# A change to a kernel

A Trainium2 kernel in raw Bass. Each change is traced through the code before it is run; then its result is given, and at the end why.

## The inputs

The reference program's inputs, by name, type and shape:

~~~text
x: float32 [4, 256, 256]
ctx_2048: float32 [4, 256, 256]
pos_BxS2: int32 [4, 256]
itok_BxS_4096_4607: int32 [4, 256]
L0_attn_wq: float32 [256, 256]
L0_attn_wk: float32 [256, 256]
L0_attn_wv: float32 [256, 256]
L0_attn_wo: float32 [256, 256]
L0_attn_fq1_w: float32 [16, 16]
L0_attn_fq1_b: float32 [16]
L0_attn_fq2_w: float32 [16, 16]
L0_attn_fq2_b: float32 [16]
L0_attn_fk1_w: float32 [16, 16]
L0_attn_fk1_b: float32 [16]
L0_attn_fk2_w: float32 [16, 16]
L0_attn_fk2_b: float32 [16]
L0_attn_norm_w: float32 [16]
L0_xattn_Wq: float32 [2048, 256]
L0_xattn_Wk: float32 [512, 256]
L0_xattn_Wv: float32 [512, 256]
L0_xattn_Wo: float32 [256, 2048]
L0_xattn_q_norm_w: float32 [128]
L0_xattn_k_norm_w: float32 [128]
L0_ffn_w_fc: float32 [640, 256]
L0_ffn_w_proj: float32 [256, 640]
L1_attn_in_proj_weight: float32 [1024, 256]
L1_attn_conv1d_weight: float32 [512, 4]
L1_attn_x_proj_weight: float32 [160, 512]
L1_attn_dt_proj_weight: float32 [512, 128]
L1_attn_dt_proj_bias: float32 [512]
L1_attn_A_log: float32 [512, 16]
L1_attn_D: float32 [512]
L1_attn_out_proj_weight: float32 [256, 512]
L1_xattn_Wq: float32 [256, 256]
L1_xattn_Wk: float32 [256, 256]
L1_xattn_Wv: float32 [256, 256]
L1_ffn_W_gate: float32 [16, 256]
L1_ffn_W_qkv: float32 [768, 256]
L2_attn_w_qkv: float32 [768, 256]
L2_attn_b_qkv: float32 [768]
L2_attn_w_out: float32 [256, 256]
L2_attn_b_out: float32 [256]
L2_xattn_Wq: float32 [256, 256]
L2_xattn_bq: float32 [256]
L2_xattn_Wkv: float32 [256, 512]
L2_xattn_bkv: float32 [512]
L2_xattn_Wp: float32 [256, 256]
L2_xattn_bp: float32 [256]
L2_ffn_router_w: float32 [8, 256]
L2_ffn_wg: float32 [8, 256, 256]
L2_ffn_wu: float32 [8, 256, 256]
L2_ffn_wd: float32 [8, 256, 256]
L3_attn_W_rvk: float32 [768, 256]
L3_attn_W_out: float32 [256, 256]
L3_attn_time_decay: float32 [256]
L3_attn_time_first: float32 [256]
L3_xattn_Wi: float32 [768, 16]
L3_xattn_bi: float32 [16]
L3_xattn_Wf: float32 [768, 16]
L3_xattn_bf: float32 [16]
L3_xattn_ln_scale: float32 [256]
L3_ffn_w_gate_up: float32 [2048, 256]
L3_ffn_w_down: float32 [256, 1024]
~~~

## The kernel

This version passes the check below. Parts that the changes do not touch are left out, as marked.

~~~python
from contextlib import ExitStack, contextmanager
import numpy as np
import concourse.bass as bass
from concourse import mybir
P = 128
B, S, D = 4, 256, 256
TOK = B * S
NT = TOK // P
F32 = mybir.dt.float32
BF16 = mybir.dt.bfloat16
I32 = mybir.dt.int32
ALU = mybir.AluOpType
# ... lines 13 to 22 left out
def rows(v):
    v = np.asarray(v).reshape(1, -1)
    return np.broadcast_to(v, (P, v.shape[1]))
def cols(v):
    return np.asarray(v).reshape(-1, P).T
def block_diag(w, n):
    out = np.zeros((P, P), w.dtype)
# ... lines 30 to 32 left out
def few(w, parts=P):
    out = np.zeros((parts, w.shape[1]), w.dtype)
    out[:w.shape[0]] = w
    return out
def pack_weights(a):
    T = lambda n: channel_rows(np.ascontiguousarray(a[n].T))
    n16 = lambda n: cols(np.tile(a[n], 16))
    L = {}
    L["L0_attn"] = dict(
# ... lines 42 to 44 left out
        fb=np.concatenate([n16("L0_attn_fq1_b")[:, :1], n16("L0_attn_fq2_b")[:, :1],
                           n16("L0_attn_fk1_b")[:, :1], n16("L0_attn_fk2_b")[:, :1]], 1),
        norm=rows(np.tile(a["L0_attn_norm_w"], 16)))
# ... lines 48 to 57 left out
    kv = np.concatenate([a["L1_xattn_Wk"], a["L1_xattn_Wv"]], 0).reshape(256, 2, 256)
    L["L1_xattn"] = dict(wq=T("L1_xattn_Wq"), wk=channel_rows(np.ascontiguousarray(kv[:, 0].T)),
                         wv=channel_rows(np.ascontiguousarray(kv[:, 1].T)))
# ... lines 61 to 70 left out
        L["L2_ffn"][n] = w.transpose(2, 0, 1).reshape(2, P, 8, 256).transpose(1, 2, 0, 3).reshape(P, -1)
    L["L3_attn"] = dict(rvk=T("L3_attn_W_rvk"), wout=T("L3_attn_W_out"),
                        td=cols(a["L3_attn_time_decay"]), tf=cols(a["L3_attn_time_first"]))
    L["L3_xattn"] = dict(wi=channel_rows(a["L3_xattn_Wi"]), wf=channel_rows(a["L3_xattn_Wf"]),
                         bi=few(a["L3_xattn_bi"].reshape(16, 1)), bf=few(a["L3_xattn_bf"].reshape(16, 1)),
                         ln=rows(a["L3_xattn_ln_scale"]))
    L["L3_ffn"] = dict(gu=T("L3_ffn_w_gate_up"), dn=T("L3_ffn_w_down"))
    return L
def shape_constants():
    p, j = np.arange(P)[:, None], np.arange(P)[None, :]
    f = np.float32
    inv_freq = (f(1.0) / np.power(f(10000.0), np.arange(0, P, 2, dtype=f) / f(P))).astype(f)
    return dict(
        ident=(p == j).astype(f),
# ... lines 85 to 91 stand in the diff
def pack(parts):
    at, n = {}, 0
    for k, v in parts.items():
        at[k] = (n, v.shape[1])
        n += v.shape[1]
    return np.ascontiguousarray(np.concatenate(list(parts.values()), 1).astype(np.float32, copy=False)), at
class Count:
    def __init__(self, eng, sem):
        self.eng, self.sem, self.n = eng, sem, 0
    def __call__(self, ins):
        self.n += 1
        ins.then_inc(self.sem, 1)
        self.eng.wait_ge(self.sem, self.n)
class Core:
    count = 0
def places(g, ctx):
    def sb(name, shape, dtype=F32):
        g.count += 1
        return ctx.enter_context(g.nc.sbuf_tensor(f"{name}_{g.count}", shape, dtype))
# ... lines 111 to 115 left out
def stage(g, names):
    nc = g.nc
    with ExitStack() as ctx:
        sems = [ctx.enter_context(nc.semaphore(n)) for n in names.split()]
        with nc.Block() as block:
            yield (block, *sems)
        for s in sems:
            nc.gpsimd.sem_clear(s)
        nc.all_engine_barrier()
def bcast(ap, n):
    return ap.unsqueeze(len(ap.shape)).to_broadcast([*ap.shape, n])
def mid(ap, n):
    return ap.unsqueeze(1).to_broadcast([ap.shape[0], n, *ap.shape[1:]])
def dense(g, jobs, name="dense"):
    nc = g.nc
    NB = 6
    with ExitStack() as ctx:
        sb, pb = places(g, ctx)
        ps = [pb(f"{name}_ps{i}", [P, 512]) for i in range(NB)]
        with stage(g, f"{name}_product {name}_stored_even {name}_stored_odd") as (
                block, product, stored_even, stored_odd):
            stored = (stored_even, stored_odd)
            @block.tensor
            def _(pe):
                for i, (pairs, m, n, _) in enumerate(jobs):
                    if i >= NB:
                        pe.wait_ge(stored[i % 2], (i - NB) // 2 + 1)
                    for k, (lhs, rhs) in enumerate(pairs):
                        if rhs is g.ident:
# ... lines 145 to 161 left out
def put(g, dst, bias=None, scale=None):
    def store(e, ps):
        src = ps
        if len(dst.shape) == 3:
            src = ps.rearrange("p (a b) -> p a b", a=dst.shape[1])
        if e is g.nc.scalar:
            return e.activation(dst, src, ACT.Identity, bias=0.0 if bias is None else bias,
# ... lines 169 to 177 left out
def channel_jobs(g, w, src, kt, m_tiles, store_of, tokens=TOK, m=P):
# ... lines 179 to 192 left out
def transpose_jobs(g, src, dst, tiles=NT, ct=2, ident=None, store_of=None):
# ... lines 194 to 200 left out
def layer_norm(g, weights=None, out=None):
    nc = g.nc
    Y, X, XT = g.Y, g.X, g.XT
    with ExitStack() as ctx:
        sb, pb = places(g, ctx)
# ... lines 206 to 208 left out
        with stage(g, "ln_var ln_std ln_chain ln_x ln_turned") as (
                block, var_ready, std_ready, chain_sem, x_ready, turned):
            @block.vector
            def _(dve):
                link = Count(dve, chain_sem)
# ... lines 214 to 222 left out
                for t in range(NT):
                    nc.vector.tensor_scalar(X[:, t, :], Y[:, t, :], mv[:, t, 0:1], mv[:, t, 1:2],
                                            ALU.subtract, ALU.mult).then_inc(x_ready, 1)
# ... lines 226 to 252 left out
def load(g, a):
    nc = g.nc
    with stage(g, "first_in") as (block, first_in):
        @block.sync
        def _(sp):
            sp.dma_start(g.XT[:], a["xT"]).then_inc(first_in, 16)
            sp.dma_start(g.CT[:], a["ctxT"]).then_inc(first_in, 16)
# ... lines 260 to 268 left out
def causal_core(g, q, kT, v, width, o, gates=None):
    nc = g.nc
    U = B * 16
    G = U // 4
    with ExitStack() as ctx:
        sb, pb = places(g, ctx)
# ... lines 275 to 280 left out
        if gates is not None:
            parts, at = gates
            pm = [pb(f"cc_m{i}", [P, 384]) for i in range(2)]
            E = [sb(f"cc_e{i}", [P, 384]) for i in range(3)]
        with stage(g, "cc_zeroed cc_q_masked cc_scored cc_exp cc_weighted cc_used cc_out_stored cc_out_turned "
# ... lines 286 to 295 left out
            def scores(u):
                b, h = u // 16, u % 16
                if u >= 3:
                    nc.tensor.wait_ge(weighted, u - 2)
# ... lines 300 to 314 left out
            def outputs(i):
                b, c = i // 4, i % 4
                nc.tensor.wait_ge(weighted, 4 * i + 4)
                if i == 0:
                    nc.tensor.wait_ge(zeroed, 2)
# ... lines 320 to 345 left out
            def store_out(i):
# ... lines 347 to 349 left out
                nc.scalar.copy(ob[i % 2][:, :], po[i % 2][:, :]).then_inc(out_stored, 1)
            @block.scalar
            def _(act):
                for u in range(U + 3):
                    b, h = u // 16, u % 16
                    if gates is not None and u < U:
                        act.wait_ge(scored, u + 1)
                        if u >= 3:
                            act.wait_ge(weighted, u - 2)
# ... lines 359 to 368 left out
            def _(dve):
                for i in range(2):
                    nc.vector.memset(po[i][:, :], 0.0).then_inc(zeroed, 1)
                for u in range(U + 6):
                    if u < U:
# ... lines 374 to 379 left out
                        nc.vector.tensor_tensor(w[u % 8][:], sc[u % 3][:, 0:384].rearrange("p (a b) -> p a b", a=3),
                                                g.keep3 if gates is None else
                                                E[u % 3][:, :].rearrange("p (a b) -> p a b", a=3),
                                                ALU.mult).then_inc(weighted, 1)
# ... lines 384 to 389 left out
        sb, pb = places(g, ctx)
# ... lines 391 to 418 left out
def out_residual(g, src, w, kt, bias=None, scale=None, tiles=range(NT)):
    nc = g.nc
    with ExitStack() as ctx:
        sb, pb = places(g, ctx)
        ps = [pb(f"res_ps{i}", [P, 256]) for i in range(4)]
        with stage(g, "res_product res_summed res_chain") as (block, product, summed, chain):
            @block.tensor
            def _(pe):
                for i, t in enumerate(tiles):
                    if i >= 4:
                        pe.wait_ge(summed, i - 3)
# ... lines 430 to 434 left out
            def _(dve):
                for i, t in enumerate(tiles):
                    dve.wait_ge(product, i + 1)
                    nc.vector.scalar_tensor_tensor(g.Y[:, t, :], ps[i % 4][:, :], 1.0 if scale is None else scale,
                                                   g.X[:, t, :], ALU.mult, ALU.add).then_inc(summed, 1)
                if bias is not None:
                    dve.wait_ge(summed, len(tiles))
# ... lines 442 to 446 left out
        sb, pb = places(g, ctx)
# ... lines 448 to 472 left out
def feature_products(g, W, q0, q1, k0, k1, kT, fb):
    nc = g.nc
    with ExitStack() as ctx:
        sb, pb = places(g, ctx)
        ps = [pb(f"fp_ps{i}", [P, 512]) for i in range(4)]
        with stage(g, "fp_product fp_multiplied") as (block, product, multiplied):
            @block.tensor
            def _(pe):
                for i in range(8):
                    if i >= 4:
                        pe.wait_ge(multiplied, i - 3)
                    src, w = ((q0, W("fq2")), (k0, W("fk2")))[i // 4]
# ... lines 485 to 487 left out
            def _(dve):
                for i in range(8):
                    dve.wait_ge(product, i + 1)
                    a, dst, bc = ((q1, q1, 1), (k1, kT, 3))[i // 4]
# ... lines 492 to 495 left out
def rope_tables(g, c, r):
# ... lines 497 to 502 left out
    with ExitStack() as ctx:
        sb, pb = places(g, ctx)
        pi, pf = sb("rope_pi", [P, 16], I32), sb("rope_pf", [P, 16])
        f, n = (sb(f"rope_{x}", [P, 16, 64]) for x in "fn")
        with stage(g, "rope_in rope_angles rope_sines rope_chain") as (block, pos_in, angles, sines, chain):
# ... lines 508 to 512 left out
            def _(dve):
# ... lines 514 to 524 left out
                nc.vector.tensor_scalar(c[:], c[:], -1.0, np.pi / 2, ALU.mult, ALU.add).then_inc(angles, 1)
# ... lines 526 to 533 left out
        sb, pb = places(g, ctx)
# ... lines 535 to 537 left out
def gqa(g, W, cos, sin):
# ... lines 539 to 542 left out
    N, U = 16 * B, 16 * B
    SCALE = 128 ** -0.5
    with ExitStack() as ctx:
        sb, pb = places(g, ctx)
# ... lines 547 to 549 left out
        po, py = pb("gq_o", [P, 256]), pb("gq_y", [P, 2, 256])
# ... lines 551 to 580 left out
        with stage(g, "gq_proj gq_copied gq_weighted gq_sine gq_cosine gq_squared gq_reduced gq_rotated gq_mean "
# ... lines 582 to 586 left out
            def project(n):
# ... lines 588 to 590 left out
                if j < 8:
                    kt = j % 4
                    src, t, w = (g.CT, g.XT)[kt // 2], 2 * b + kt % 2, wk if j < 4 else wv
                else:
                    src, t, w = g.XT, 2 * b + j % 2, wq[:, :, (j - 8) // 2 * 512:(j - 8) // 2 * 512 + 512]
# ... lines 596 to 628 left out
            def outputs(c):
# ... lines 630 to 632 left out
                if c >= 1:
                    nc.tensor.wait_ge(stored, c)
# ... lines 635 to 638 left out
            def project_out(c):
                b, u = c // 16, c % 16
                nc.tensor.wait_ge(stored, c + 1)
# ... lines 642 to 664 left out
            def _(pool):
                for n in range(N):
# ... lines 667 to 673 left out
                    nc.gpsimd.tensor_tensor(heads(xw[r % 2]), heads(x[r % 2]), mid(kn if kt is not None else qn, 4),
                                            ALU.mult).then_inc(weighted, 1)
                    pool.wait_ge(weighted, r + 1)
# ... lines 677 to 682 left out
            def copy_item(n):
                b, j = n // 16, n % 16
                nc.scalar.wait_ge(proj, n + 1)
                if is_roped(n):
                    r = roped(n)[1]
                    if r >= 2:
                        nc.scalar.wait_ge(weighted, r - 1)
# ... lines 690 to 695 left out
                nc.scalar.copy(dst, pj[:, :]).then_inc(copied, 1)
# ... lines 697 to 702 left out
            def store_item(n):
# ... lines 704 to 713 left out
                nc.scalar.copy(dst, pi[:]).then_inc(item_stored, 1)
            @block.scalar
            def _(act):
                for s in range(U + LAG + 4):
# ... lines 718 to 740 left out
                    if 0 <= c - 2 < U:
# ... lines 742 to 744 left out
                        nc.scalar.copy(ot[c % 2][:, :], po[:, :]).then_inc(stored, 1)
                    if 0 <= c - 1 < U:
# ... lines 747 to 749 left out
                        nc.scalar.copy(prT[(c - 1) % 2][:, 2:4, :], pt[1][:]).then_inc(evac_a, 1)
            @block.vector
            def _(dve):
                link = Count(dve, chain)
                def rotate(n):
                    b, r, kt, t, hg = roped(n)
                    j = (kt // 2) * 8 + 2 * b + kt % 2 if kt is not None else 8 + 2 * b + t
                    dve.wait_ge(weighted, r + 1)
# ... lines 758 to 772 left out
                    nc.vector.tensor_tensor(o[:, :, 0, :], a[:, :, 0, :], s_[:, :, 1, :], ALU.subtract).then_inc(rotated, 1)
# ... lines 774 to 824 left out
def ternarize(g, items, scales, coef, name, sums=None):
# ... lines 826 to 830 left out
    with ExitStack() as ctx:
        sb, pb = places(g, ctx)
# ... lines 833 to 836 left out
        with stage(g, f"{name}_abs_s {name}_total {name}_thresh {name}_lower {name}_made {name}_chain") as (
# ... lines 838 to 857 left out
            def _(dve):
# ... lines 859 to 865 left out
                for i, (w, _, out) in enumerate(items):
                    dve.wait_ge(lower, i + 1)
                    nc.vector.scalar_tensor_tensor(out, w, up[:, i:i + 1], as_w(low[i % 2], w),
                                                   ALU.is_gt, ALU.subtract).then_inc(made, 1)
def lane_sums(g, sums, n):
    nc = g.nc
    with ExitStack() as ctx:
        sb, pb = places(g, ctx)
        w = sb("lane_w", [32, n])
        part = sb("lane_part", [32, 1])
        row = sb("lane_row", [1, 2, 16])
        ps, pall = pb("lane_ps", [1, 32]), pb("lane_all", [P, 2])
        with stage(g, "lane_in lane_summed lane_turned lane_total lane_chain lane_spread") as (
# ... lines 879 to 883 left out
            def _(dve):
                link = Count(dve, chain)
                dve.wait_ge(w_in, 16)
                nc.vector.tensor_reduce(part[:, :], w[:, :], AX.X, ALU.add, apply_absolute_value=True).then_inc(summed, 1)
# ... lines 888 to 891 left out
                nc.vector.tensor_tensor(row[:, :, 0:1], row[:, :, 0:1], row[:, :, 1:2], ALU.add).then_inc(total, 1)
                dve.wait_ge(spread, 1)
                link(nc.vector.tensor_copy(sums, pall[:, :]))
            @block.tensor
            def _(pe):
                pe.wait_ge(summed, 1)
                nc.tensor.transpose(ps[:, :], part[:, :], g.ident[0:32, 0:32]).then_inc(turned, 1)
                pe.wait_ge(total, 1)
                nc.tensor.matmul(pall[:, :], g.ones[0:1, :], row[:, :, 0], start=True, stop=True).then_inc(spread, 1)
# ... lines 901 to 904 left out
        sb, pb = places(g, ctx)
# ... lines 906 to 943 left out
def L1_attn(g, W):
    nc = g.nc
    CT, NS = 4, 16
    win, xp, dtw, wout = W("win", 2), W("xp", 4), W("dt"), W("wout", 4)
    with ExitStack() as ctx:
        sb, pb = places(g, ctx)
        xc, zs = sb("xc", [P, CT, TOK]), sb("zs", [P, CT, TOK])
        delta = sb("delta", [P, CT, TOK])
        bc = sb("bc", [2 * NS, TOK])
# ... lines 953 to 971 left out
        y = sb("y", [P, CT, TOK])
        selective_scan(g, W, delta, xc, bc, y)
        with stage(g, "gate_skip gate_done") as (block, skipped, done):
            @block.vector
            def _(dve):
                dd = W("dd")
                for m in range(CT):
                    nc.vector.scalar_tensor_tensor(y[:, m, :], xc[:, m, :], dd[:, m:m + 1], y[:, m, :],
                                                   ALU.mult, ALU.add).then_inc(skipped, 1)
                dve.wait_ge(skipped, CT)
# ... lines 982 to 984 left out
def conv_silu(g, W, xr, xc, zs):
    nc = g.nc
    cw = W("cw", 4)
    with stage(g, "conv_tap conv_gate conv_silu") as (block, tap, gated, silud):
        @block.vector
        def _(dve):
            link = Count(dve, tap)
# ... lines 992 to 1007 left out
def softplus(g, x):
    nc = g.nc
    CT = x.shape[1]
    with ExitStack() as ctx:
        sb, pb = places(g, ctx)
        e, ln = sb("sp_e", x.shape), sb("sp_ln", x.shape)
        series = [sb(f"sp_series{i}", [x.shape[0], x.shape[2]]) for i in range(2)]
        with stage(g, "sp_abs sp_exp sp_log sp_chain") as (block, absd, exped, logged, chain):
            @block.scalar
            def _(act):
                for m in range(CT):
                    act.wait_ge(absd, m + 1)
                    nc.scalar.activation(e[:, m, :], e[:, m, :], ACT.Exp, scale=-1.0).then_inc(exped, 1)
                for m in range(CT):
# ... lines 1022 to 1024 left out
            def _(dve):
                link = Count(dve, chain)
                for m in range(CT):
                    nc.vector.scalar_tensor_tensor(e[:, m, :], x[:, m, :], -1.0, x[:, m, :], ALU.mult,
                                                   ALU.max).then_inc(absd, 1)
                for m in range(CT):
                    s, em = series[m % 2][:, :], e[:, m, :]
                    dve.wait_ge(exped, m + 1)
                    link(nc.vector.tensor_scalar(s, em, -0.25, 1 / 3, ALU.mult, ALU.add))
                    link(nc.vector.scalar_tensor_tensor(s, s, 0.0, em, ALU.add, ALU.mult))
                    link(nc.vector.scalar_tensor_tensor(s, s, -0.5, em, ALU.add, ALU.mult))
                    link(nc.vector.scalar_tensor_tensor(s, s, 1.0, em, ALU.add, ALU.mult))
                    dve.wait_ge(logged, m + 1)
                    link(nc.vector.tensor_scalar(em, em, 2.0 ** -6, None, ALU.is_lt))
                    link(nc.vector.copy_predicated(ln[:, m, :], em.bitcast(I32), s))
                    link(nc.vector.scalar_tensor_tensor(x[:, m, :], x[:, m, :], 0.0, ln[:, m, :], ALU.max, ALU.add))
def selective_scan(g, W, delta, xc, bc, y):
    nc = g.nc
    CT, NS, HT = 4, 16, 512
    U = 2 * NS * CT
    with ExitStack() as ctx:
# ... lines 1046 to 1077 stand in the diff
                            last = nc.scalar.copy(y[:, c, hf * HT:hf * HT + HT], acc[c][:, :])
                        last.then_inc(stored, 1)
            @block.tensor
            def _(pe):
                def spread_rows(k):
# ... lines 1083 to 1093 stand in the diff
                        spread_rows(i // CT + 1)
                    if hf == 1 and n == 0 and m == 0:
                        pe.wait_ge(stored, 1)
                    pe.wait_ge(weighted, i + 1)
                    nc.tensor.matmul(acc[m][:, :], g.ident, hc[i % 3][:, :], start=(n == 0),
# ... lines 1099 to 1126 stand in the diff
        src = x if a == 0 else r
        copies = e.tensor_copy(slots, src.unsqueeze(2).to_broadcast([P, x.shape[1], 3, x.shape[2]]))
        if a < 2:
            link(copies)
            link(e.tensor_tensor(r, src, slots[:, :, 0, :], ALU.subtract))
    return copies
def L1_xattn(g, W):
    nc = g.nc
    with ExitStack() as ctx:
        sb, pb = places(g, ctx)
        q, k = sb("q", [P, NT, 256]), sb("k", [P, NT, 256])
        v = sb("v", [P, NT, 32, 9])
        jobs = token_jobs(g, g.XT, W("wq", 2), 2, 256, lambda t, c, n: put(g, q[:, t, :]))
        jobs += token_jobs(g, g.CT, W("wk", 2), 2, 256, lambda t, c, n: put(g, k[:, t, :]))
        jobs += token_jobs(g, g.CT, W("wv", 2), 2, 256, lambda t, c, n: put(g, v[:, t, :, 0:8]))
# ... lines 1142 to 1145 left out
def bounded_core(g, q, k, v):
    nc = g.nc
    G = B * 8
    SLOTS = 12
    KR = 8 * SLOTS
    with ExitStack() as ctx:
        sb, pb = places(g, ctx)
# ... lines 1153 to 1157 left out
        parts = [[sb(f"bc_{n}_parts{i}", [P, 64, SLOTS, 8], BF16) for n in "qk"] for i in range(2)]
        rest = [sb(f"bc_rest{i}", [P, 64, 8]) for i in range(3)]
# ... lines 1160 to 1164 left out
        with stage(g, "bc_zeroed bc_chain_pool bc_chain_dve bc_split_q bc_split_k bc_split_first bc_turned_q bc_turned_k bc_stored_q "
                      "bc_stored_k bc_scored bc_exp bc_used bc_out_stored bc_out_turned bc_recip bc_normed bc_added") as (
                block, zeroed, chain_pool, chain_dve, split_q, split_k, split_first, turned_q, turned_k, stored_q, stored_k, scored,
# ... lines 1168 to 1170 left out
            def _(pool):
                for i in range(2):
                    for x in parts[i]:
                        nc.gpsimd.memset(x[:, :, 9:SLOTS, :], 0.0).then_inc(zeroed, 1)
                link = Count(pool, chain_pool)
                nc.gpsimd.memset(v[:, :, :, 8:9], 1.0).then_inc(zeroed, 1)
                for b in range(1, B):
                    if b >= 2:
                        pool.wait_ge(turned_k, 8 * (b - 1))
                    split_terms(nc.gpsimd, link, heads(k, b), rest[1][:], parts[b % 2][1][:], True).then_inc(split_k, 1)
                    pool.wait_ge(split_k, b)
            def turns(i, j, dst, done, stored):
                b, c = i // 8, i % 8
                if i >= 1:
                    nc.tensor.wait_ge(stored, i)
                x = parts[b % 2][j]
# ... lines 1187 to 1191 left out
            def both_turns(i):
                if i == 0:
                    nc.tensor.wait_ge(zeroed, 7)
# ... lines 1195 to 1241 left out
            def store_keys(i, copy):
# ... lines 1243 to 1246 left out
                copy(ks[i % 2][:], pk[:]).then_inc(stored_k, 1)
# ... lines 1248 to 1259 left out
            def _(dve):
                link = Count(dve, chain_dve)
                for i in range(2):
                    nc.vector.memset(po[i][:, :], 0.0).then_inc(zeroed, 1)
                split_terms(nc.vector, link, heads(q, 0), rest[0][:], parts[0][0][:], False).then_inc(split_first, 1)
                split_terms(nc.vector, link, heads(k, 0), rest[2][:], parts[0][1][:], True).then_inc(split_first, 1)
# ... lines 1266 to 1308 left out
        sb, pb = places(g, ctx)
# ... lines 1310 to 1341 left out
def pick_heads(g, lg, kv, ks, vs):
    nc = g.nc
    with ExitStack() as ctx:
        sb, pb = places(g, ctx)
# ... lines 1346 to 1348 left out
        with stage(g, "ph_shifted ph_exp ph_chain") as (block, shifted, exped, chain):
# ... lines 1350 to 1354 left out
            def _(dve):
                link = Count(dve, chain)
                link(nc.vector.tensor_reduce(mx[:, :], lg[:], AX.X, ALU.max))
                nc.vector.tensor_tensor(e[:], lg[:], bcast(mx[:, :], 16), ALU.subtract).then_inc(shifted, 1)
# ... lines 1359 to 1373 left out
def shared_core(g, qT, km, vs):
    nc = g.nc
    U = B * 16
    G = U // 4
    with ExitStack() as ctx:
        sb, pb = places(g, ctx)
# ... lines 1380 to 1389 left out
        with stage(g, "sh_zeroed sh_scored sh_max sh_exp sh_turned sh_copied sh_used sh_out_stored sh_out_turned "
# ... lines 1391 to 1410 left out
            def outputs(i):
                b = i // 4
                nc.tensor.wait_ge(copied, 4 * i + 4)
                if i == 0:
                    nc.tensor.wait_ge(zeroed, 2)
# ... lines 1416 to 1444 left out
            def _(act):
                for i in range(U + 2):
# ... lines 1447 to 1454 left out
                    if i >= 2:
# ... lines 1456 to 1459 left out
                        nc.scalar.copy(prT[u % 8][:], pt[u % 2][:]).then_inc(copied, 1)
# ... lines 1461 to 1481 left out
            def _(dve):
                for i in range(2):
                    nc.vector.memset(po[i][:, :], 0.0).then_inc(zeroed, 1)
# ... lines 1485 to 1498 left out
        sb, pb = places(g, ctx)
# ... lines 1500 to 1511 left out
def single_core(g, qT, kT, v, oT):
    nc = g.nc
    with ExitStack() as ctx:
        sb, pb = places(g, ctx)
# ... lines 1516 to 1521 left out
        with stage(g, "si_scored si_max si_bias si_exp si_recip si_normed si_turned si_copied si_out si_stored") as (
                block, scored, maxed, biased, exped, recip, normed, turned, copied, out_ready, stored):
            @block.tensor
            def _(pe):
# ... lines 1526 to 1542 left out
                def outputs(b):
                    pe.wait_ge(copied, b + 1)
                    if b >= 2:
                        pe.wait_ge(stored, b - 1)
# ... lines 1547 to 1581 left out
            def _(act):
                for i in range(B + 2):
# ... lines 1584 to 1590 left out
                    if i >= 2:
                        b = i - 2
                        act.wait_ge(out_ready, b + 1)
                        nc.scalar.copy(oT[:, :, b * S:b * S + S], po[b % 2][:]).then_inc(stored, 1)
# ... lines 1595 to 1597 left out
        sb, pb = places(g, ctx)
# ... lines 1599 to 1647 left out
        sb, pb = places(g, ctx)
# ... lines 1649 to 1660 left out
def spread_heads(g, q, k, sk, qT, kT):
    nc = g.nc
    with ExitStack() as ctx:
        sb, pb = places(g, ctx)
# ... lines 1665 to 1668 left out
        with stage(g, "sp_chain sp_made sp_turned sp_storedq sp_storedk") as (
# ... lines 1670 to 1697 left out
            def _(pe):
                for t in range(NT):
                    pe.wait_ge(made, t + 1)
                    for j, (src, stored) in enumerate(((qs, stored_q), (ks, stored_k))):
                        if t >= 2:
                            pe.wait_ge(stored, t - 1)
# ... lines 1704 to 1713 left out
def quantized_core(g, qT, kT, vi, sq, o):
    nc = g.nc
    U = NT * 16
    LN255 = float(np.log(255.0))
    with ExitStack() as ctx:
        sb, pb = places(g, ctx)
# ... lines 1720 to 1726 left out
        with stage(g, "qc_scored qc_max qc_bias qc_exp qc_rounded qc_turned qc_copied qc_used qc_recip qc_norm") as (
# ... lines 1728 to 1744 left out
            def outputs(u):
# ... lines 1746 to 1749 left out
                hc = slice(16 * h, 16 * h + 16)
# ... lines 1751 to 1773 left out
            def _(dve):
                for i in range(U + 1):
# ... lines 1776 to 1782 left out
                    if i >= 1:
# ... lines 1784 to 1787 left out
                        nc.vector.tensor_scalar(pi[u % 3][:, :], e[u % 3][:, :], RND, RND, ALU.add,
                                                ALU.subtract).then_inc(rounded, 1)
# ... lines 1790 to 1794 left out
            def _(act):
                for i in range(U + 2):
# ... lines 1797 to 1803 left out
                    if i >= 2:
# ... lines 1805 to 1808 left out
                        nc.scalar.copy(prT[u % 2][:], pt[u % 2][:]).then_inc(copied, 1)
def quantize_tokens(g, xqT, inv):
    nc = g.nc
    with ExitStack() as ctx:
        sb, pb = places(g, ctx)
# ... lines 1814 to 1816 left out
        with stage(g, "qt_chain qt_scaled qt_made qt_turned qt_stored") as (block, chain, scaled, made, turned, stored):
            @block.vector
            def _(dve):
# ... lines 1820 to 1826 left out
                for t in range(NT):
                    dve.wait_ge(scaled, t + 1)
                    nc.vector.tensor_scalar(xq[:, t, :], xf[:, t, :], RND, None, ALU.subtract).then_inc(made, 1)
# ... lines 1830 to 1837 left out
            def _(act):
                for c in range(2):
                    act.wait_ge(turned, c + 1)
                    nc.scalar.copy(xqT[:, c, :], ps[c][:].rearrange("p t q -> p (t q)")).then_inc(stored, 1)
                act.wait_ge(stored, 2)
# ... lines 1843 to 1846 left out
        sb, pb = places(g, ctx)
# ... lines 1848 to 1865 left out
def expert_masks(g, lg, mask, mb, sc, fac):
    nc = g.nc
    E = 8
    with ExitStack() as ctx:
        sb, pb = places(g, ctx)
# ... lines 1871 to 1875 left out
        with stage(g, "em_chain em_mask em_turned em_rows em_spread em_stored") as (
# ... lines 1877 to 1893 left out
            def _(pe):
# ... lines 1895 to 1899 left out
                for i in range(2 * E):
                    e, n = i // 2, i % 2
                    if i >= 4:
                        pe.wait_ge(stored, i - 3)
                    nc.tensor.matmul(ps[i % 4][:, :], g.ident[0:E, e:e + 1].to_broadcast([E, P]),
                                     mT[:, n * 512:n * 512 + 512], start=True, stop=True).then_inc(spread, 1)
            @block.scalar
            def _(act):
                for i in range(2 * E):
                    act.wait_ge(spread, i + 1)
                    nc.scalar.copy(mb[:, i // 2, i % 2 * 512:i % 2 * 512 + 512], ps[i % 4][:, :]).then_inc(stored, 1)
                act.wait_ge(stored, 2 * E)
def expert_core(g, wgu, wd, xqT, mb, inv, fac):
    nc = g.nc
    E = 8
    with ExitStack() as ctx:
        sb, pb = places(g, ctx)
# ... lines 1917 to 1924 left out
        py = [pb(f"ec_y{i}", [P, 256]) for i in range(2)]
        with stage(g, "ec_chain ec_xm ec_gu ec_relu ec_h ec_max ec_q ec_turned ec_hT ec_hm ec_y ec_sum") as (
# ... lines 1927 to 1929 left out
            def _(dve):
# ... lines 1931 to 1937 left out
                for t in range(NT):
# ... lines 1939 to 1952 left out
                    nc.vector.tensor_scalar(hq[t % 2][:, :], H[t % 2][:, :], RND, None, ALU.subtract).then_inc(quantized, 1)
# ... lines 1954 to 1957 left out
                for t in range(NT):
                    dve.wait_ge(y_ready, t + 1)
                    nc.vector.scalar_tensor_tensor(g.Y[:, t, :], py[t % 2][:, :], out[:, t:t + 1], g.X[:, t, :],
                                                   ALU.mult, ALU.add).then_inc(summed, 1)
                dve.wait_ge(summed, NT)
            @block.scalar
            def _(act):
                for t in range(NT):
# ... lines 1966 to 1969 left out
                    if t >= 1:
                        act.wait_ge(turned, t)
                        nc.scalar.copy(hT[:, :, (t - 1) * P:t * P], pt[(t - 1) % 2][:]).then_inc(hT_ready, 1)
                act.wait_ge(turned, NT)
                nc.scalar.copy(hT[:, :, (NT - 1) * P:NT * P], pt[(NT - 1) % 2][:]).then_inc(hT_ready, 1)
            @block.tensor
            def _(pe):
# ... lines 1977 to 1996 left out
                for t in range(NT):
                    if t >= 2:
                        pe.wait_ge(summed, t - 1)
# ... lines 2000 to 2007 left out
        sb, pb = places(g, ctx)
# ... lines 2009 to 2016 left out
def decayed_mean(g, W, r, v, k):
    nc = g.nc
    td, u = W("td"), W("tf")
    with ExitStack() as ctx:
        sb, pb = places(g, ctx)
# ... lines 2022 to 2025 left out
        before = lambda x, m: x[:, m, :, 0:S]
        after = lambda x, m: x[:, m, :, 1:S + 1]
        flat = lambda x, m: x[:, m].rearrange("p b t -> p (b t)")
        with stage(g, "dm_wexp dm_decay_arg dm_decay dm_input_arg dm_input dm_now_arg dm_now dm_gate dm_chain") as (
                block, wexp, decay_arg, decay, input_arg, inputs, now_arg, now, gate, chain):
            @block.scalar
            def _(act):
                nc.scalar.activation(w[:, :], td, ACT.Exp).then_inc(wexp, 1)
                for m in range(2):
                    act.wait_ge(decay_arg, m + 1)
                    nc.scalar.activation(flat(a2, m), flat(a2, m), ACT.Exp).then_inc(decay, 1)
# ... lines 2037 to 2045 left out
            def _(dve):
# ... lines 2047 to 2052 left out
                for m in range(2):
# ... lines 2054 to 2059 left out
                    nc.vector.scalar_tensor_tensor(a2[:, m], before(o, m), wm, after(o, m), ALU.add,
                                                   ALU.subtract).then_inc(decay_arg, 1)
                    nc.vector.tensor_tensor(b2[:, m], km, after(o, m), ALU.subtract).then_inc(input_arg, 1)
                    link(nc.vector.scalar_tensor_tensor(no[:, m], km, um, before(o, m), ALU.add, ALU.max))
                    nc.vector.tensor_tensor(ea[:, m], before(o, m), no[:, m], ALU.subtract).then_inc(now_arg, 1)
                    nc.vector.scalar_tensor_tensor(eb[:, m], km, um, no[:, m], ALU.add, ALU.subtract).then_inc(now_arg, 1)
                for m in range(2):
                    vm = view(v, m)
                    dve.wait_ge(inputs, m + 1)
                    dve.wait_ge(decay, m + 1)
# ... lines 2070 to 2087 left out
def L3_xattn(g, W):
# ... lines 2089 to 2091 left out
    with ExitStack() as ctx:
        sb, pb = places(g, ctx)
# ... lines 2094 to 2097 left out
        parts = sb("M_parts", [P, TOK], BF16)
# ... lines 2099 to 2124 left out
def gate_sums(g, ig, fg, parts, at, floor):
    nc = g.nc
    with ExitStack() as ctx:
        sb, pb = places(g, ctx)
        F, a, fm = sb("gs_F", [16, TOK]), sb("gs_a", [16, TOK]), sb("gs_fm", [16, TOK])
        M, rest = sb("gs_M", [16, TOK]), sb("gs_rest", [16, TOK])
        pa, pf = pb("gs_pa", [P, NT, 16]), pb("gs_pf", [P, NT, 16])
        with stage(g, "gs_chain gs_a gs_fm gs_turned gs_stored gs_zeroed") as (
                block, chain, a_ready, fm_ready, turned, stored, zeroed):
            @block.gpsimd
            def _(pool):
                nc.gpsimd.memset(parts[:, :], 0.0).then_inc(zeroed, 1)
            @block.vector
            def _(dve):
# ... lines 2139 to 2144 left out
                nc.vector.tensor_tensor(a[:, :], ig[:, :], F[:, :], ALU.subtract).then_inc(a_ready, 1)
# ... lines 2146 to 2151 left out
                dve.wait_ge(zeroed, 1)
                for j in range(3):
                    src = M if j == 0 else rest
# ... lines 2155 to 2167 left out
            def _(act):
                act.wait_ge(turned, 2)
                nc.scalar.activation(floor[:], pf[:], ACT.Exp, scale=-1.0).then_inc(stored, 1)
                act.wait_ge(stored, 1)
def memory_norm(g, o, floor, ln):
    nc = g.nc
    with ExitStack() as ctx:
        sb, pb = places(g, ctx)
        nrm, nr2, mu, var = (sb(f"mn_{n}", [P, NT, 16]) for n in ("n", "n2", "mu", "var"))
        h, sq = sb("mn_h", [P, NT, 16, 16]), sb("mn_sq", [P, NT, 16, 16])
        with stage(g, "mn_chain mn_centred mn_squared mn_var mn_std") as (
# ... lines 2179 to 2187 left out
            def _(dve):
# ... lines 2189 to 2197 left out
                for t in range(NT):
                    nc.vector.tensor_tensor(h[:, t], h[:, t], bcast(mu[:, t, :], 16), ALU.subtract).then_inc(centred, 1)
# ... lines 2200 to 2211 left out
def L3_ffn(g, W):
    nc = g.nc
    FF = 1024
    with ExitStack() as ctx:
        sb, pb = places(g, ctx)
# ... lines 2217 to 2230 left out
        py = [pb(f"f3_y{i}", [P, 256]) for i in range(2)]
        with stage(g, "f3_cin f3_product f3_silu f3_h f3_chain f3_q f3_turned f3_hT f3_y f3_sum") as (
                block, cin_ready, product, silud, h_ready, chain, quantized, turned, hT_ready, y_ready, summed):
            @block.tensor
            def _(pe):
# ... lines 2236 to 2252 left out
                def down(t):
                    pe.wait_ge(hT_ready, t + 1)
                    if t >= 2:
                        pe.wait_ge(summed, t - 1)
# ... lines 2257 to 2268 left out
            def _(act):
                act.wait_ge(cin_ready, 1)
                for i in range(NT + 1):
# ... lines 2272 to 2279 left out
                    if i >= 1:
# ... lines 2281 to 2284 left out
                        nc.scalar.copy(hT[t % 2][:], pt[t % 2][:]).then_inc(hT_ready, 1)
            @block.vector
            def _(dve):
                link = Count(dve, chain)
                nc.vector.tensor_scalar(cin[:, :], inv[:, :], sc[:, 0:1], None, ALU.mult).then_inc(cin_ready, 1)
                dve.wait_ge(cin_ready, 1)
                def add(t):
                    dve.wait_ge(y_ready, t + 1)
                    nc.vector.scalar_tensor_tensor(g.Y[:, t, :], py[t % 2][:, :], out[:, t:t + 1], g.X[:, t, :],
                                                   ALU.mult, ALU.add).then_inc(summed, 1)
                for t in range(NT):
# ... lines 2296 to 2310 left out
                    nc.vector.tensor_scalar(hq[t % 2][:, :], h[t % 2][:, :], RND, None, ALU.subtract).then_inc(quantized, 1)
# ... lines 2312 to 2314 left out
                dve.wait_ge(summed, NT)
def program(nc, a, out, parts, spans, const_at, first=0, last=11):
    g = Core()
    g.nc = nc
    with ExitStack() as ctx:
        sb, pb = places(g, ctx)
        g.X, g.Y, g.XT, g.CT = sb("X", [P, NT, D]), sb("Y", [P, NT, D]), sb("XT", [P, 2, TOK]), sb("CT", [P, 2, TOK])
        g.consts = sb("consts", [P, sum(n for _, n in const_at.values())])
        width = max(spans[i][1] + spans[i + 1][1] for i in range(len(spans) - 1))
        region = sb("weights", [P, width])
        g.wbuf = [region[:, 0:n] if i % 2 == 0 else region[:, width - n:width] for i, (_, n) in enumerate(spans)]
        const = lambda n: g.consts[:, const_at[n][0]:const_at[n][0] + const_at[n][1]]
        g.ident = const("ident")
        g.keep = const("keep")
        g.deny_q = const("deny_q")
        g.deny_k = const("deny_k")
        g.third = const("third")
        g.eighth = const("eighth")
        g.inv_freq = const("inv_freq")
        g.ones = const("ones")
        g.rank = const("rank")
        keep3 = sb("keep3", [P, 3, P])
# ... lines 2337 to 2343 stand in the diff
        g.weights_in = ctx.enter_context(nc.semaphore("weights_in"))
        g.result_out = ctx.enter_context(nc.semaphore("result_out"))
        load(g, a)
        with stage(g, "keep_made") as (block, keep_made):
            @block.vector
            def _(dve):
                nc.vector.tensor_copy(keep3[:, 0, :], g.keep).then_inc(keep_made, 1)
                nc.vector.tensor_copy(keep3[:, 1, :], g.ones).then_inc(keep_made, 1)
                nc.vector.tensor_copy(keep3[:, 2, :], g.keep).then_inc(keep_made, 1)
                nc.vector.tensor_copy(g.ident_b, g.ident).then_inc(keep_made, 1)
                nc.vector.tensor_copy(g.deny_b, g.deny_q).then_inc(keep_made, 1)
                nc.vector.tensor_copy(g.deny_kb, g.deny_k).then_inc(keep_made, 1)
                nc.vector.tensor_copy(g.third_b, g.third).then_inc(keep_made, 1)
                dve.wait_ge(keep_made, 7)
            @block.sync
# ... lines 2359 to 2362 left out
        for i in range(first, last + 1):
            def W(name, k=None, i=i):
                n0, n = parts[i][name]
# ... lines 2366 to 2375 left out
def layouts(inputs):
    a = {k: np.asarray(v) for k, v in inputs.items()}
    packed = pack_weights(a)
    blocks, spans, parts, n0 = [], [], [], 0
    for name in LAYERS:
        w, at = pack(packed[name])
        blocks.append(w)
        parts.append(at)
# ... lines 2384 to 2386 left out
    tm = lambda t: np.ascontiguousarray(t.reshape(NT, P, D).transpose(1, 0, 2))
    cm = lambda t: np.ascontiguousarray(t.reshape(TOK, 2, P).transpose(2, 1, 0))
    pt = lambda t: np.ascontiguousarray(t.reshape(NT, P).T)
    arrays = dict(x=tm(a["x"]), xT=cm(a["x"]), ctx=tm(a["ctx_2048"]), ctxT=cm(a["ctx_2048"]),
                  pos=pt(a["pos_BxS2"]), itok=pt(a["itok_BxS_4096_4607"]), consts=consts,
                  lanes=np.ascontiguousarray(np.concatenate(
                      [a["L0_ffn_w_fc"].reshape(-1, 16).T, a["L0_ffn_w_proj"].reshape(-1, 16).T], 0)),
                  weights=np.ascontiguousarray(np.concatenate(blocks, 1)))
    return arrays, parts, spans, const_at
def kernel(**inputs):
    import concourse.bacc as bacc
    from concourse.bass_utils import run_bass_kernel_spmd
    arrays, parts, spans, const_at = layouts(inputs)
# ... lines 2400 to 2403 left out
    program(nc, a, out, parts, spans, const_at)
    r = run_bass_kernel_spmd(nc, [{f"in_{n}": v for n, v in arrays.items()}], core_ids=[0])
    y = np.asarray(r.results[0]["out_x"])
    return np.ascontiguousarray(y.transpose(1, 0, 2)).reshape(B, S, D)
~~~

## The check

Each version is built for the chip and then run in the instruction-level simulator with its race detector on. The run must end, and the outputs must be finite and agree with the reference within bounds. A version can fail by a data race, a semaphore race, a deadlock, NaN or inf, wrong values, a read of memory that it has not written, or a refusal by the build. The simulator fills memory that was never written with NaN and refuses most reads of bytes that still belong to an earlier tile. The race detector takes semaphore waits and drains, with what follows from them, as order. Queue order serves between TensorE's matmuls and transposes, except in the row-tile case below; on another engine it does not order a compute instruction's write after an earlier compute instruction's read, whatever the distance. It also counts as data races, when nothing orders them, two engines on one PSUM bank and 32-partition quadrant, reads included; two matmuls from different row tiles of one tiling mode into one bank and quadrant; and two Pool instructions in which different Q7 cores both read or both write the same 16 partitions, the cores being counted from each operand's start partition. A wait on an engine's compute instruction covers its earlier compute instructions. Most reads of SBUF or PSUM bytes last written under another tensor's name are refused, padding included.

## Change 1, to the kernel above

~~~diff
--- before.py
+++ after.py
@@ -85,7 +85,7 @@
         keep=(p <= j).astype(f),
         deny_q=np.where(j > p, f(NEG), f(0)),
         deny_k=np.where(p > j, f(-NEG), f(0)),
-        third=((p % 32 == np.arange(16)[None, :]) & (p < 96)).astype(f),
+        third=((p % 32 == np.arange(32)[None, :]) & (p < 96)).astype(f),
         eighth=(p // 16 == np.arange(8)[None, :]).astype(f),
         inv_freq=rows(inv_freq), ones=np.ones((P, P), f),
         rank=rows(np.arange(16, 0, -1).astype(f)))
@@ -1046,32 +1046,50 @@
         sb, pb = places(g, ctx)
         A = sb("ss_A", [P, CT, NS])
         dx = sb("ss_dx", [P, CT, TOK])
+        parts = sb("ss_parts", [96, TOK], BF16)
+        rest = y[0:32, 0, :]
         acc = [pb(f"ss_acc{i}", [P, HT]) for i in range(CT)]
         bcp = [[pb(f"ss_{n}{i}", [P, HT]) for n in "bc"] for i in range(2)]
+        brow = [sb(f"ss_brow{i}", [P, HT]) for i in range(2)]
         decay = [sb(f"ss_decay{i}", [P, 2, S]) for i in range(3)]
         h = [sb(f"ss_h{i}", [P, HT]) for i in range(2)]
         u_in = [sb(f"ss_u{i}", [P, HT]) for i in range(2)]
         hc = [sb(f"ss_hc{i}", [P, HT]) for i in range(3)]
-        with stage(g, "ss_aexp ss_aneg ss_zeroed ss_dx ss_spread ss_weighted ss_decayed ss_input ss_state "
-                      "ss_summed ss_stored") as (
-                block, aexp, aneg, zeroed, dx_ready, spread, weighted, decayed, input_ready, state, summed,
-                stored):
+        with stage(g, "ss_aexp ss_aneg ss_zeroed ss_chain ss_parts ss_dx ss_spread ss_brow ss_weighted ss_decayed "
+                      "ss_input ss_state ss_summed ss_stored") as (
+                block, aexp, aneg, zeroed, chain, parts_ready, dx_ready, spread, brow_ready, weighted, decayed,
+                input_ready, state, summed, stored):
             order = [(hf, n, m) for hf in range(2) for n in range(NS) for m in range(CT)]
             @block.gpsimd
             def _(pool):
                 for i in range(3):
                     nc.gpsimd.memset(decay[i][:], 0.0).then_inc(zeroed, 1)
+                pool.wait_ge(dx_ready, 1)
+                for i, (hf, n, m) in enumerate(order):
+                    pool.wait_ge(brow_ready, i // CT + 1)
+                    if i >= 2:
+                        pool.wait_ge(state, i - 1)
+                    nc.gpsimd.tensor_tensor(u_in[i % 2][:, :], dx[:, m, hf * HT:hf * HT + HT],
+                                            brow[i // CT % 2][:, :], ALU.mult).then_inc(input_ready, 1)
             @block.scalar
             def _(act):
+                def copy_brow(k):
+                    act.wait_ge(spread, k + 1)
+                    if k >= 2:
+                        act.wait_ge(input_ready, CT * (k - 1))
+                    nc.scalar.copy(brow[k % 2][:, :], bcp[k % 2][0][:, :]).then_inc(brow_ready, 1)
                 nc.scalar.activation(A[:], W("alog", CT), ACT.Exp).then_inc(aexp, 1)
                 act.wait_ge(aneg, 1)
                 act.wait_ge(zeroed, 3)
+                copy_brow(0)
                 for i, (hf, n, m) in enumerate(order):
                     if i >= 3:
                         act.wait_ge(state, i - 2)
                     dv = delta[:, m, hf * HT:hf * HT + HT].rearrange("p (b t) -> p b t", b=2)
                     nc.scalar.activation(decay[i % 3][:, :, 1:S], dv[:, :, 1:S], ACT.Exp,
                                          scale=A[:, m, n:n + 1]).then_inc(decayed, 1)
+                    if m == 2 and i // CT + 1 < 2 * NS:
+                        copy_brow(i // CT + 1)
                     if n == NS - 1 and m == CT - 1:
                         act.wait_ge(summed, i + 1)
                         for c in range(CT):
@@ -1083,11 +1101,13 @@
                     hf, n = k // NS, k % NS
                     if k >= 2:
                         pe.wait_ge(weighted, CT * (k - 1))
+                        pe.wait_ge(brow_ready, k - 1)
                     for j in range(2):
                         r = NS * j + n
-                        last = nc.tensor.matmul(bcp[k % 2][j][:, :], g.ident[0:2 * NS, r:r + 1].to_broadcast([2 * NS, P]),
-                                                bc[:, hf * HT:hf * HT + HT], start=True, stop=True)
+                        last = nc.tensor.matmul(bcp[k % 2][j][:, :], g.third_b[0:96, r:r + 1].to_broadcast([96, P]),
+                                                parts[:, hf * HT:hf * HT + HT], start=True, stop=True)
                     last.then_inc(spread, 1)
+                pe.wait_ge(parts_ready, 1)
                 spread_rows(0)
                 for i, (hf, n, m) in enumerate(order):
                     if m == 0 and i // CT + 1 < 2 * NS:
@@ -1099,28 +1119,34 @@
                                      stop=(n == NS - 1)).then_inc(summed, 1)
             @block.vector
             def _(dve):
+                link = Count(dve, chain)
+                for j in range(3):
+                    src = bc if j == 0 else rest
+                    row = parts[32 * j:32 * j + 32, :]
+                    last = nc.vector.tensor_copy(row, src[:, :])
+                    if j < 2:
+                        link(last)
+                        link(nc.vector.tensor_tensor(rest[:, :], src[:, :], row, ALU.subtract))
+                last.then_inc(parts_ready, 1)
                 dve.wait_ge(aexp, 1)
                 nc.vector.tensor_scalar(A[:], A[:], -1.0, None, ALU.mult).then_inc(aneg, 1)
                 nc.vector.tensor_tensor(dx[:], delta[:], xc[:], ALU.mult).then_inc(dx_ready, 1)
-                dve.wait_ge(dx_ready, 1)
-                for i, (hf, n, m) in enumerate(order):
-                    k = i // CT
-                    dve.wait_ge(spread, k + 1)
-                    if i >= 2:
-                        dve.wait_ge(state, i - 1)
-                    nc.vector.tensor_tensor(u_in[i % 2][:, :], dx[:, m, hf * HT:hf * HT + HT], bcp[k % 2][0][:, :],
-                                            ALU.mult).then_inc(input_ready, 1)
-                    dve.wait_ge(input_ready, i + 1)
-                    dve.wait_ge(decayed, i + 1)
-                    if i >= 2:
-                        dve.wait_ge(weighted, i - 1)
-                    nc.vector.tensor_tensor_scan(h[i % 2][:, :], decay[i % 3][:].rearrange("p b t -> p (b t)"),
-                                                 u_in[i % 2][:, :], 0.0, ALU.mult, ALU.add).then_inc(state, 1)
-                    dve.wait_ge(state, i + 1)
-                    if i >= 3:
-                        dve.wait_ge(summed, i - 2)
-                    nc.vector.tensor_tensor(hc[i % 3][:, :], h[i % 2][:, :], bcp[k % 2][1][:, :],
-                                            ALU.mult).then_inc(weighted, 1)
+                for i in range(U + 1):
+                    if i < U:
+                        dve.wait_ge(input_ready, i + 1)
+                        dve.wait_ge(decayed, i + 1)
+                        if i >= 2:
+                            dve.wait_ge(weighted, i - 1)
+                        nc.vector.tensor_tensor_scan(h[i % 2][:, :], decay[i % 3][:].rearrange("p b t -> p (b t)"),
+                                                     u_in[i % 2][:, :], 0.0, ALU.mult, ALU.add).then_inc(state, 1)
+                    if i >= 1:
+                        j = i - 1
+                        dve.wait_ge(state, j + 1)
+                        if j >= 3:
+                            dve.wait_ge(summed, j - 2)
+                        nc.vector.tensor_tensor(hc[j % 3][:, :], h[j % 2][:, :], bcp[j // CT % 2][1][:, :],
+                                                ALU.mult).then_inc(weighted, 1)
+                dve.wait_ge(weighted, U)
 def split_terms(e, link, x, r, dst, keys, steps=range(3)):
     for a in steps:
         slots = dst[:, :, 3 * a:3 * a + 3, :] if keys else dst[:, :, a:9:3, :]
@@ -2337,7 +2363,7 @@
         g.keep3 = keep3[:, :, :]
         ident_b = sb("ident_b", [P, P], BF16)
         g.ident_b = ident_b[:, :]
-        deny_b, deny_kb, third_b = sb("deny_b", [P, P], BF16), sb("deny_kb", [P, P], BF16), sb("third_b", [P, 16], BF16)
+        deny_b, deny_kb, third_b = sb("deny_b", [P, P], BF16), sb("deny_kb", [P, P], BF16), sb("third_b", [P, 32], BF16)
         g.deny_b, g.deny_kb, g.third_b = deny_b[:, :], deny_kb[:, :], third_b[:, :]
         g.a = a
         g.weights, g.spans = a["weights"], spans
~~~

### Trace

1. The diff, hunk by hunk.
 - `third` widens from 16 to 32 columns in the packed constants.
 - `selective_scan` gains `parts` ([96, 1024] BF16), `rest` (a view of `y[0:32, 0, :]`) and `brow` (two of [128, 512] fp32), plus semaphores `chain`, `parts_ready` and `brow_ready`.
 - Pool takes over the `u_in` product. ACT gains `copy_brow`, which reads PSUM `bcp[k % 2][0]`.
 - PE spreads rows from `third_b` and `parts`, and waits on `brow_ready` and `parts_ready`.
 - DVE gains a three-term split, loses its `u_in` multiply and its `dx_ready` and `spread` waits, and runs the `hc` multiply one item late over `U + 1` trips.
 - `third_b` widens to [P, 32].

2. Widened constant. Does `tensor_copy(g.third_b, g.third)` still match? Both are [128, 32]. Columns 0 to 15 keep their values, because p % 32 == c does not depend on the width. Other users of `third` sit in left-out lines and cannot be read here. In the new matmul r = NS * j + n reaches 31, inside 32 columns, and column r has ones at partitions r, r+32 and r+64, which picks the three terms of row r.

3. Split on DVE. `bc` is [32, TOK].
 - j=0: copy `bc` to `parts[0:32]`, link, `rest = bc - parts[0:32]`, link.
 - j=1: copy `rest` to `parts[32:64]`, link, `rest = rest - parts[32:64]`, link.
 - j=2: copy to `parts[64:96]`, which increments `parts_ready`.

 All 96 rows that PE reads are written under their own name. `rest` is written at j=0 before it is read. `y` is later overwritten by ACT only after `summed`, which follows `parts_ready`, so that reuse is ordered.

4. Operand legality at j=1: `rest` starts at partition 0 and `row` at partition 32, so one `tensor_tensor` has two SBUF inputs in different quadrants. The Trainium skill's page "VectorE: DVE Perf Modes" says the back end refuses such start partitions in a `tensor_tensor`, and that the pair can hang the chip when a later instruction follows with no wait. The hang form is closed by `link(...)`, which waits on the instruction itself. Whether this build applies the refusal is not shown by any printed line. It stays a possible fault, ranked below.

5. PSUM. `acc` takes four banks and `bcp` four: eight of 2 KiB, the whole memory. ACT reads `bcp[·][0]` and DVE reads `bcp[·][1]`, different banks. Can PE overwrite either early? For k=2 it waits `weighted` >= 4 and `brow_ready` >= 1, which are exactly the readers of k=0. At k=31 it waits 120 and 30. Both close.

6. Removed `spread` wait on DVE. Does the read of `bcp[j // CT % 2][1]` still follow the matmul? Item j's scan waited `input_ready` j+1, Pool's product j waited `brow_ready` j//4 + 1, and the ACT copy waited `spread` k+1, which sits on the second matmul. The chain is complete. The removed `dx_ready` wait moves to Pool's `pool.wait_ge(dx_ready, 1)`.

7. Pool slots. `u_in[i % 2]` is rewritten after `state` >= i-1, when scan i-2 has finished; for i=2 that is 1. `brow[k % 2]` is rewritten after `input_ready` >= 4(k-1); for k=2 that is 4, all of group 0. Pool's operands are all SBUF, which its lack of a PSUM port requires. Both close.

8. DVE slots. Scan i rewrites `h[i % 2]` after `weighted` >= i-1, so multiply i-2 is done, and that one was issued in trip i-1. `hc[j % 3]` waits `summed` >= j-2. Trip 0 only scans; trip 1 scans item 1, then multiplies item 0. In every middle trip the order is scan i first, multiply i-1 second.

9. Does any engine wait for multiply i-1 before enabling scan i? ACT in an ordinary trip waits `state` >= i-2. For `copy_brow(k+1)` at m=2, i=4k+2, it waits `spread` k+2. PE issues that spread at its trip 4k, needing `weighted` >= 4k and `brow_ready` >= k. DVE reaches multiply 4k-1 in trip 4k, after scan 4k, whose decay was ACT's trip 4k, before this wait. Ordinary trips close.

10. The half boundary is the other ACT wait. With `n == NS - 1 and m == CT - 1` the first hit is i = 15*4 + 3 = 63, hf=0. ACT issues decay 63 (`decayed` = 64), then stands at `act.wait_ge(summed, i + 1)`, that is, 64.
 - `summed` 64 needs PE's matmul 63, which waits at `pe.wait_ge(weighted, i + 1)`, that is, 64.
 - `weighted` 64 is multiply j=63, issued in DVE trip i=64.
 - Trip 64 has `i < U` (U = 128), so it first runs `dve.wait_ge(input_ready, 65)` and `dve.wait_ge(decayed, 65)`, then scan 64.
 - `decayed` 65 is ACT's activation of trip 64, behind the `summed` wait in ACT's queue.

11. Test for a way out. `input_ready` 65 needs `brow_ready` 17, issued by ACT at i=62 as `copy_brow(16)`. It waits `spread` 17, issued by PE at trip 60, and is met. So Pool is not blocking; only `decayed` 65 is missing. No other instruction increments `decayed` or `weighted`. The old code issued multiply 63 before any wait for decay 64, so the `summed` wait could be met; the one-item delay removes that. The cycle is ACT on `summed` 64, PE on `weighted` 64, DVE on `decayed` 65, ACT. It is closed, whatever the timing.

12. Remaining places. The final half ends cleanly on paper: at i=128 the scan is skipped and multiply 127 runs, so `summed` 128 would be met. Growth in SBUF is about 6 KiB per partition and the total cannot be formed here.

13. Weighing. The cycle of steps 10 and 11 is certain on every schedule, in the middle of the first scan. The quadrant pair of step 4 would come earlier, at the build, if the build refuses it, but nothing printed establishes that this build does. No data race was found. The forecast is that the run stops with ACT, PE and DVE waiting on each other at item 63.

Verdict before the run: it deadlocks (chance of passing: 3 in 100).

### Result

The version deadlocked.

~~~text
DeadlockException: Deadlock detected!
simulate(): machine quiescent with 17 timeline(s) still parked — deadlock:
  Core 0: ACT waits for PE, PE waits for DVE, DVE waits for ACT.
  Core 0: ACT is stuck at I-8164 (TensorCopy, kernel.py:1096): ss_summed (Sem224) is 63 and must be >= 64. PE I-8540 (Matmult, kernel.py:1118) would add 1, but
~~~

## Trying a fix

Step 10 found this fault. The message's ACT at `kernel.py:1096`, with `ss_summed` 63 of 64, is the half-boundary wait; PE's Matmult I-8540 owes the missing 1, and the text is cut after "but". The repair must issue multiply 63 before DVE waits for decay 64.

~~~diff
--- before.py
+++ after.py
@@ -1140,6 +1140,5 @@
                         nc.vector.tensor_tensor_scan(h[i % 2][:, :], decay[i % 3][:].rearrange("p b t -> p (b t)"),
                                                      u_in[i % 2][:, :], 0.0, ALU.mult, ALU.add).then_inc(state, 1)
-                    if i >= 1:
-                        j = i - 1
+                    for j in range(i - (i % (NS * CT) > 0), i + ((i + 1) % (NS * CT) == 0)):
                         dve.wait_ge(state, j + 1)
                         if j >= 3:
~~~

Trip 63 now issues multiplies 62 and 63, trip 64 none, and trip 127 issues 126 and 127; trip 128 is empty. Thus `weighted` reaches 64 without decay 64, and the total stays 128. Each multiply keeps its `state` and `summed` waits, and all other items keep the delay. No storage is added. A fault after item 63 that the deadlock hid, or wrong values from the three-term split, is the remaining risk. Chance of passing: 88 in 100.

The patched version passed the check.

The pass, in the simulator and not on a chip, confirms that the cycle is gone and that no later fault fails the check. The patch cures it by moving multiply 63 ahead of scan 64 and its waits; multiply 127 goes from trip 128 to trip 127, which leaves its place in DVE's queue as it was, and trip 128 does nothing. The one-item delay otherwise stays. The sentence before the run that the repair must issue multiply 63 before DVE waits for decay 64 is too strict: ACT's branch could instead store the half after decay 64. The split's quadrant pair stays as it was.

## Why change 1 failed

The deciding rule is one of order: each engine passes the waits in its queue in order, so a wait that needs another engine's last product must not stand ahead of the increment that engine needs first.

The same ACT wait stood in the passing kernel. There DVE multiplied item i within trip i, before it waited for the next decay. A chip would hang too: the Trainium skill's page on debugging hangs lists an unsatisfiable set of semaphore waits as a cause.

The trace in hindsight. The forecast was right, and steps 10 and 11 decided it; their counts hold on a recount. Step 4's open doubt is settled for this check only: the build did not refuse the split, since the simulator ran, and the patched version keeps those lines. The page "VectorE: DVE Perf Modes" still says the back end refuses such a `tensor_tensor`; the pass settles nothing about the chip there. Steps 2 and 12 left other users of `third` and the SBUF total to lines not printed; the pass shows no fault from either in this check.

To carry over. When a loop is software-pipelined so that a product is issued after the next item's waits, check every wait on another engine that needs the last product of a group before it supplies the next item's input, by running the group boundary with numbers.
